# A change to a kernel

A Trainium2 kernel in Tile. Each change is traced through the code before it is run; then its result is given, and at the end why.

## The inputs

From the reference program:

~~~python
kernel_name = 'mk_conv_attn_hybrid_d4_conv_nhwc128_a96a21'
~~~

The reference program's inputs, by name, type and shape:

~~~text
x: float32 [4, 56, 56, 128]
L0_conv_ln1_w: float32 [128]
L0_conv_ln1_b: float32 [128]
L0_conv_w_qkv: float32 [128, 384]
L0_conv_b_qkv: float32 [384]
L0_conv_rpb: float32 [4, 49]
L0_conv_w_proj: float32 [128, 128]
L0_conv_b_proj: float32 [128]
L0_conv_ln2_w: float32 [128]
L0_conv_ln2_b: float32 [128]
L0_conv_w_fc1: float32 [128, 512]
L0_conv_b_fc1: float32 [512]
L0_conv_w_fc2: float32 [512, 128]
L0_conv_b_fc2: float32 [128]
L1_conv_Wf: float32 [128, 128]
L1_conv_bf: float32 [128]
L1_conv_Wi: float32 [128, 128]
L1_conv_bi: float32 [128]
L1_conv_Wd: float32 [128, 128]
L1_conv_bd: float32 [128]
L1_conv_A_real: float32 [64, 7, 7]
L1_conv_A_imag: float32 [64, 7, 7]
L1_conv_B_real: float32 [64, 7, 7]
L1_conv_B_imag: float32 [64, 7, 7]
L2_attn_Wq: float32 [128, 128]
L2_attn_bq: float32 [128]
L2_attn_Wk: float32 [128, 128]
L2_attn_bk: float32 [128]
L2_attn_Wv: float32 [128, 128]
L2_attn_bv: float32 [128]
L2_ffn_router_w: float32 [128, 8]
L2_ffn_router_b: float32 [8]
L2_ffn_expert_w: float32 [8, 128, 128]
L2_ffn_expert_b: float32 [8, 128]
L3_attn_rotation_params: float32 [16384]
L3_attn_entangle_params: float32 [16384]
L3_attn_Wq: float32 [128, 128]
L3_attn_Wk: float32 [128, 128]
L3_attn_Wv: float32 [128, 128]
L3_ffn_gate_w: float32 [64, 128]
L3_ffn_gate_b: float32 [64]
L3_ffn_weight1: float32 [64, 129, 512]
L3_ffn_weight2: float32 [64, 513, 128]
~~~

## The kernel

This version passes the check below. Parts that the changes do not touch are left out, as marked.

~~~python
from contextlib import ExitStack
import numpy as np
import concourse.bass as bass
import concourse.tile as tile
from concourse import mybir
from concourse.masks import make_identity
F32 = mybir.dt.float32
AF = mybir.ActivationFunctionType
ALU = mybir.AluOpType
AX = mybir.AxisListType
PSUM = bass.MemoryType.PSUM
DRAM = bass.MemoryType.DRAM
B, H, W, C = 4, 56, 56, 128
TOK = H * W
P = 2 * W
NT = TOK // P
GT = 4
NG = NT // GT
GW = GT * P
NH, HD = 4, 32
# ... lines 21 to 28 left out
HALF = TOK // 2
NE = 8
EC, HID, KT = 64, 512, 8
# ... lines 32 to 34 left out
LOTS = (2, 3)
# ... lines 36 to 39 left out
AHEAD = 3
# ... lines 41 to 43 left out
class Env:
# ... lines 45 to 92 left out
    def normalise(self, out, b, t, mv, rs):
        self.nc.vector.tensor_scalar(
            out, self.x[b][:, t, :], mv[:, t, 0:1], rs[:, t : t + 1], ALU.subtract, ALU.mult
        )
    def transposed(self, psum, xn):
        ps = psum.tile([128, 512], F32, tag="one", name="xT_ps")
# ... lines 99 to 101 left out
def neighbourhood_of_any_scores(env: Env):
    for b in range(1, B):
        env.fetch(b)
    with ExitStack() as ctx:
# ... lines 106 to 109 left out
        sp = ctx.enter_context(tc.tile_pool(name="a_small", bufs=2))
        wp = ctx.enter_context(tc.tile_pool(name="a_work", bufs=3))
        ps2 = ctx.enter_context(tc.tile_pool(name="a_ps2", bufs=2, space=PSUM))
        ps1 = ctx.enter_context(tc.tile_pool(name="a_ps1", bufs=4, space=PSUM))
# ... lines 114 to 156 left out
        for b in range(B):
            x = env.x[b]
            mv, rs = env.stats(sp, b)
            for g in range(NG):
                xn = wp.tile([P, GT, C], F32, tag="xn", name="xn")
                for j in range(GT):
                    env.normalise(xn[:, j, :], b, g * GT + j, mv, rs)
                ps = env.transposed(ps1, xn)
# ... lines 165 to 179 left out
                q_ps = ps1.tile([128, 512], F32, tag="one", name="q_ps")
# ... lines 181 to 186 left out
                k_ps = ps1.tile([128, 512], F32, tag="one", name="k_ps")
# ... lines 188 to 196 left out
            for u0 in range(0, WP // 2, 4):
                n = min(4, WP // 2 - u0)
                v_ps = ps1.tile([128, 4, C], F32, tag="one", name="v_ps")
# ... lines 200 to 208 left out
            def scores(t, pair, total):
                s_ps = ps2.tile([P, 2, 512], F32, tag="two", name="s_ps")
                for j in range(2):
                    n = 2 * pair + j
# ... lines 213 to 221 left out
                nc.vector.tensor_tensor(
                    s, s_ps[:, :, :KW], bias[:, 2 * pair : 2 * pair + 2, :], ALU.add
# ... lines 224 to 227 left out
                for j in range(2):
                    n = 2 * pair + j
# ... lines 230 to 237 left out
            def values(t, pair, e, o_ps):
                for j in range(2):
                    n = 2 * pair + j
                    eT_ps = ps1.tile([KC, 4, P], F32, tag="one", name="eT_ps")
# ... lines 242 to 265 left out
            def projected(t, o):
                oT_ps = ps1.tile([128, 512], F32, tag="one", name="oT_ps")
# ... lines 268 to 272 left out
                y_ps = ps1.tile([128, 512], F32, tag="one", name="y_ps")
# ... lines 274 to 276 left out
            steps = [(t, pair) for t in range(NT) for pair in range(2)]
            for i in range(len(steps) + 1):
                if i < len(steps):
                    t, pair = steps[i]
                    if pair == 0:
                        totals[t] = sp.tile([P, NH], F32, tag="total", name="total", bufs=3)
                    ahead[i] = scores(t, pair, totals[t])
                if i == 0:
                    continue
                t, pair = steps[i - 1]
                if pair == 0:
                    o_ps = ps1.tile([128, 512], F32, tag="one", name="o_ps")
                values(t, pair, ahead.pop(i - 1), o_ps)
                if pair == 0 and done is not None:
                    projected(*done)
                if pair == 1:
# ... lines 293 to 295 left out
            for g in range(NG):
                tiles = slice(g * GT, (g + 1) * GT)
                xn = wp.tile([P, GT, C], F32, tag="xn", name="xn")
                for j in range(GT):
                    env.normalise(xn[:, j, :], b, g * GT + j, mv, rs)
# ... lines 301 to 306 left out
                ps = env.transposed(ps1, xn)
# ... lines 308 to 310 left out
                for k in range(4):
                    h_ps = ps1.tile([128, 512], F32, tag="one", name="h_ps")
# ... lines 313 to 316 left out
                f_ps = ps1.tile([P, GT, C], F32, tag="one", name="f_ps")
# ... lines 318 to 327 left out
def head_norms(env, psum, pool, w, b_q, b_k, heads):
    nc = env.nc
    sq = pool.tile([128, 2 * C], F32, tag="sq", name="sq")
    nc.vector.tensor_tensor(sq, w[:, 0 : 2 * C], w[:, 0 : 2 * C], ALU.mult)
    part = pool.tile([128, 2 * NH], F32, tag="part", name="part")
    nc.vector.tensor_reduce(part, sq.rearrange("p (n d) -> p n d", d=HD), AX.X, ALU.add)
# ... lines 334 to 336 left out
    n_ps = psum.tile([128, 512], F32, tag="one", name="n_ps")
    nc.tensor.matmul(n_ps[:1, 0 : 2 * NH], env.ones[:, 0:1], part, start=True, stop=True)
# ... lines 339 to 343 left out
def neighbourhood_of_safe_scores(env: Env, f, first, others):
    with ExitStack() as ctx:
# ... lines 346 to 348 left out
        sp = ctx.enter_context(tc.tile_pool(name="n_small", bufs=3))
        wp = ctx.enter_context(tc.tile_pool(name="n_work", bufs=2))
        ps1 = ctx.enter_context(tc.tile_pool(name="n_ps1", bufs=2, space=PSUM))
# ... lines 352 to 373 left out
        for i in range(3):
            q = cp.tile([128, 8, WP], F32, tag=f"q{i}", name=f"q{i}")
            nc.gpsimd.memset(q, 0.0)
            q_pads.append(q)
        stripes = [(b, s) for b in range(B) for s in range(NG)]
# ... lines 379 to 381 left out
        held = [{} for _ in range(n)]
        statistics = [{} for _ in range(B)]
# ... lines 384 to 396 left out
        def ahead(i):
# ... lines 398 to 405 left out
            elif s == NG - 1:
                rs, off = roots(all_of["mv"], NT)
                for s2 in range(NG):
                    of = slice(s2 * GT, (s2 + 1) * GT)
                    held[b * NG + s2]["norm"] = rs[:, of], off[:, of]
# ... lines 411 to 423 left out
        def tokens(i):
            ps = env.transposed(ps1, held[i]["xn"])
            nc.scalar.copy(
                by_rows(xnT_all, i), ps.rearrange("p (r j c) -> p r j c", r=8, c=8)
            )
        def keys(i):
            k_ps = ps1.tile([128, 512], F32, tag="one", name="k_ps")
# ... lines 431 to 439 left out
        def queries(i):
            q_ps = ps1.tile([128, 512], F32, tag="one", name="q_ps")
# ... lines 442 to 450 left out
        def values(i):
            k0, k1, n = key_rows(i)
            held[i]["v"] = v = wp.tile([KB, NB, C], F32, tag="v", name="v", bufs=1)
            for j0 in range(0, NB, 4):
                m = min(4, NB - j0)
                v_ps = ps1.tile([KB, 4, C], F32, tag="one", name="v_ps")
# ... lines 457 to 494 left out
        def start_sums(i):
            s = stripes[i][1]
            for name, pad in (("d", pad_w), ("o", pad_v)):
                ps = pso.tile([128, 8, 64], F32, tag=name, name=f"{name}_ps")
                held[i][name] = ps
                if s in (0, NG - 1):
# ... lines 501 to 505 left out
                for side, c0 in enumerate((0, W - 3)):
                    nc.tensor.matmul(
                        ps[:, :, c0 : c0 + 3], pad, beside[:, side, :],
                        start=(side == 0), stop=False, skip_group_check=True,
                    )
        def add_blocks(i, half):
# ... lines 512 to 516 left out
            for j in range(j0, j1):
                c0, c1 = max(0, 8 * j - 3), min(W, 8 * j + 11)
                at = c0 - (8 * j - 3)
                for h in range(NH):
                    ch = slice(HD * h, HD * (h + 1))
                    nc.tensor.matmul(
                        o_ps[ch, :, c0:c1], v[:n, j, ch], e[:, h, j - j0, :, at : at + c1 - c0],
                        start=False, stop=(j == NB - 1), skip_group_check=True,
                    )
                for h in range(NH):
                    ch = slice(HD * h, HD * (h + 1))
                    nc.tensor.matmul(
                        d_ps[ch, :, c0:c1], env.ones[:n, 0:HD],
                        e[:, h, j - j0, :, at : at + c1 - c0],
# ... lines 531 to 536 left out
        def project(i):
            oT = held[i].pop("oT")
            held[i]["y"] = y_ps = ps1.tile([P, GT, C], F32, tag="one", name="y_ps")
# ... lines 540 to 557 left out
        def mlp_tokens(i):
            held[i]["zT"] = zT = wp.tile([128, GW], F32, tag="zT", name="zT", bufs=1)
            nc.scalar.copy(zT, env.transposed(ps1, held[i]["xn"]))
# ... lines 561 to 572 left out
        def mlp_out(i):
            h = held[i]["h"]
            held[i]["f"] = f_ps = ps1.tile([P, GT, C], F32, tag="one", name="f_ps")
# ... lines 576 to 588 left out
        def constants():
# ... lines 590 to 596 left out
        def late_constants():
            b_ps = ps1.tile([128, 512], F32, tag="one", name="b_ps")
            for k in range(4):
                nc.tensor.matmul(
                    b_ps[:, k : k + 1], w_fc1[:, k * 128 : (k + 1) * 128], ln2_b,
                    start=True, stop=True,
                )
            v_ps = ps1.tile([128, 512], F32, tag="one", name="bv_ps")
            nc.tensor.transpose(v_ps[:, :P], b_v, env.ident[:P, :P])
            b_vT = sp.tile([128, 1], F32, tag="b_vT", name="b_vT", bufs=1)
            nc.vector.tensor_copy(b_vT, v_ps[:, 0:1])
            nc.vector.tensor_tensor(b_fc1, b_fc1, b_ps[:, 0:4], ALU.add)
            nc.vector.tensor_scalar(w_fc1, w_fc1, ln2_w, None, ALU.mult)
# ... lines 610 to 625 stand in the diff
            nc.scalar.activation(one, env.ones[:, 0:1], func)
        with tc.manual_schedule(
            engines={mybir.EngineType.PE, mybir.EngineType.DVE, mybir.EngineType.Activation}
        ):
            ahead(0)
            xns = [normalised(0, held[0]["norm"])]
            ahead(1)
            xns.append(normalised(1, held[1]["norm"]))
            for i in range(2):
                held[i]["xn"] = xns[i]
                tokens(i)
                if i == 0:
                    constants()
# ... lines 639 to 642 left out
            for i in range(-1, n + 2):
                new, now, past, older = i + 1 < n, 0 <= i < n, 0 <= i - 1 < n, 0 <= i - 2
                more = i + 3 < n
                late = i > NG + 1
                if past:
                    held[i - 1]["xn"] = normalised(i - 1, held[i - 1]["norm"])
                if more:
# ... lines 650 to 654 left out
                fill(late, "some")
# ... lines 656 to 665 left out
                if more:
                    tokens(i + 3)
                if new:
                    weights(i + 1, 1)
                if more:
# ... lines 671 to 677 left out
                if i < 0:
                    late_constants()
                if past:
                    table(AF.Gelu)
                    mlp_hidden(i - 1)
                if now:
                    second_norm(i)
                if new:
                    start_sums(i + 1)
                    add_blocks(i + 1, 0)
                for _ in range(3):
                    if pending < n and pending <= i + NG + 4:
# ... lines 690 to 695 stand in the diff
    v = pool.tile([p, n], F32, tag="v_eps", name="v_eps")
    nc.vector.tensor_scalar(v, var, 1e-5, None, ALU.add)
    r = pool.tile([p, n], mybir.dt.int32, tag="guess", name="guess")
    nc.vector.tensor_scalar(r, v.bitcast(mybir.dt.int32), 1, None, ALU.logical_shift_right)
    nc.vector.tensor_tensor(r, env.magic[:p, :n], r, ALU.subtract)
    y = r.bitcast(F32)
    t = pool.tile([p, n], F32, tag="newton", name="newton")
    for i in range(3):
        nc.vector.tensor_tensor(t, y, y, ALU.mult)
        nc.vector.scalar_tensor_tensor(t, t, -0.5, v, ALU.mult, ALU.mult)
        out = y if into is None or i < 2 else into
        nc.vector.scalar_tensor_tensor(out, t, 1.5, y, ALU.add, ALU.mult)
    return out
class Flow:
    def __init__(self, env, ctx, inner=None):
        tc = env.tc
        self.psum = ctx.enter_context(tc.tile_pool(name="f_ps", bufs=3, space=PSUM))
        self.ps_scores = ctx.enter_context(tc.tile_pool(name="f_ps_s", bufs=3, space=PSUM))
        self.ps_sums = ctx.enter_context(tc.tile_pool(name="f_ps_o", bufs=2, space=PSUM))
        self.const = (inner or ctx).enter_context(tc.tile_pool(name="f_const", bufs=1))
        self.small = (inner or ctx).enter_context(tc.tile_pool(name="f_small", bufs=2))
        self.work = (inner or ctx).enter_context(tc.tile_pool(name="f_work", bufs=2))
    def one(self, shape, name):
        return self.psum.tile(shape, F32, tag="one", name=name)
def norms(env, small, b):
    nc = env.nc
    out = {}
    def group(g):
        if g == 0:
            out["st"] = small.tile([P, NT, 6], F32, tag="ln_st", name="ln_st")
            out["mv"] = small.tile([P, NT, 2], F32, tag="ln_mv", name="ln_mv")
        for t in range(g * GT, (g + 1) * GT):
            nc.vector.bn_stats(out["st"][:, t, :], env.x[b][:, t, :])
            nc.vector.bn_aggr(out["mv"][:, t, :], out["st"][:, t, :])
    def root():
        mv = out["mv"]
        out["rs"] = rs = inverse_root(env, small, mv[:, :, 1])
# ... lines 733 to 742 stand in the diff
        self.env, self.is_late = env, late
        nc = env.nc
        cp = ctx.enter_context(env.tc.tile_pool(name="s_const", bufs=1, side="right"))
        self.gates_w = cp.tile([128, 3, C], F32, tag="gates_w", name="gates_w")
        self.gates_b = cp.tile([128, 4, 2], F32, tag="gates_b", name="gates_b")
        self.late = cp.tile([128, 1], F32, tag="late", name="late")
        self.group = cp.tile([128, C], F32, tag="group", name="group")
        self.tiny = cp.tile([128, 1], F32, tag="tiny", name="tiny")
        nc.gpsimd.memset(self.tiny, 1e-8)
        self.fa = cp.tile([128, 3, HALF], F32, tag="fa", name="fa")
        self.fb = cp.tile([128, 2, HALF], F32, tag="fb", name="fb")
        self.fa2 = self.fa[:, 2, :]
        self.taps = cp.tile([WAVES, 2, 2, C2], F32, tag="taps", name="taps")
# ... lines 756 to 762 stand in the diff
        nc.sync.dma_start(self.gates_b, ins["gates_b"])
        nc.sync.dma_start(self.group, ins["groups"])
        nc.sync.dma_start(self.late, ins["L0_conv_b_fc2"].unsqueeze(1))
        def constants():
            nc.vector.tensor_scalar(
                self.gates_b[:, 0, :], self.gates_b[:, 0, :], 2.0, None, ALU.add
            )
            nc.vector.tensor_scalar(self.group, self.group, 1.0 / (TOK * GC), None, ALU.mult)
            nc.vector.tensor_scalar(
                self.taps[64:WAVES, :, 1, :], self.taps[64:WAVES, :, 1, :], -1.0, None, ALU.mult
            )
            if not self.is_late:
                nc.vector.memset(self.late, 0.0)
# ... lines 776 to 778 left out
        def products(c0):
            cols = slice(c0, c0 + n)
            nc.sync.dma_start(
                waves, ins["waves"].rearrange("w (k t) -> w k t", k=2)[:, :, cols]
            )
            for i, out in enumerate((self.fa[:, 0:2], self.fb)):
                f_ps = psum.tile([128, 2, n], F32, tag="one", name="f_ps")
                for j in range(2):
                    for k, side in enumerate(self.SIDES):
                        nc.tensor.matmul(
                            f_ps[side, j, :], self.taps[:, i, j, :], waves[:, k, :],
                            start=True, stop=True,
                        )
                nc.scalar.copy(out[:, :, cols], f_ps)
            nc.scalar.activation(self.fa2[:, cols], self.fa[:, 0, cols], AF.Square)
            nc.scalar.activation(mag, self.fa[:, 1, cols], AF.Square)
        def squared(c0):
            fa2 = self.fa2[:, c0 : c0 + n]
            nc.vector.tensor_tensor(fa2, fa2, mag, ALU.add)
        def magnitudes(c0):
            fa2 = self.fa2[:, c0 : c0 + n]
            nc.scalar.activation(mag, fa2, AF.Sqrt, bias=self.tiny)
            nc.scalar.activation(gain, mag, AF.Sigmoid)
        def scaled(c0):
            fa, fa2 = self.fa[:, 0:2, c0 : c0 + n], self.fa2[:, c0 : c0 + n]
            nc.vector.tensor_scalar(mag, mag, 1e-8, None, ALU.add)
            nc.vector.reciprocal(mag, mag)
            nc.vector.scalar_tensor_tensor(gain, gain, 0.95, mag, ALU.mult, ALU.mult)
            nc.vector.tensor_tensor(
                fa, fa, gain.unsqueeze(1).to_broadcast([128, 2, n]), ALU.mult
# ... lines 809 to 820 stand in the diff
        def over_group(sums):
            ps = psum.tile([128, 512], F32, tag="one", name="g_ps")
            n = sums.shape[1]
            nc.tensor.matmul(ps[:, :n], self.group, sums, start=True, stop=True)
            out = sp.tile([128, 1], F32, tag="mean", name="mean", bufs=4)
            nc.vector.tensor_reduce(out, ps[:, :n], AX.X, ALU.add)
            return out
        def tokens(g):
            if g == 0:
                held["sums"] = sp.tile([128, NG], F32, tag="sums", name="sums")
            nc.scalar.activation(
                xT[:, g * GW : (g + 1) * GW],
                env.transposed(psum, x[:, g * GT : (g + 1) * GT, :]),
                AF.Identity,
                bias=self.late,
                accum_out=held["sums"][:, g : g + 1],
            )
        def mean():
            held["mean"] = over_group(held["sums"])
            held["minus"] = sp.tile([128, 1], F32, tag="minus", name="minus")
            nc.vector.tensor_scalar(held["minus"], held["mean"], -1.0, None, ALU.mult)
            held["squares"] = sp.tile([128, NG], F32, tag="squares", name="squares")
        def squares(g):
            scratch = self.parts[:, 0:2, :].rearrange("p r n -> p (r n)")
            nc.scalar.activation(
                scratch, xT[:, g * GW : (g + 1) * GW], AF.Square,
                bias=held["minus"], accum_out=held["squares"][:, g : g + 1],
            )
        def root():
            held["root"] = inverse_root(env, sp, over_group(held["squares"]))
        def normalise(k):
            part = xT[:, k * HALF // 2 : (k + 1) * HALF // 2]
            nc.vector.tensor_scalar(
                part, part, held["mean"], held["root"], ALU.subtract, ALU.mult
            )
        def unit(t0):
            n = UT * P
            cols = slice(t0 * P, t0 * P + n)
            places = {
                "forget": (0, 2), "h": (2, 4), "let_in": (4, 6), "delta": (6, 8), "td": (4, 8),
                "e": (8, 10), "sq": (8, 10), "one_e": (10, 12), "xs": (16, 18), "ab": (10, 12),
                "p1": (12, 14), "p2": (14, 16), "gd": (12, 16), "pq": (16, 18),
                "d2": (18, 19), "t2": (19, 20), "sq2": (20, 21), "kk": (18, 19), "rest": (19, 20),
# ... lines 864 to 867 left out
            def products(a, c):
                nc.vector.tensor_tensor(v["p1"], twice(a[:, 0]), c, ALU.mult)
                nc.vector.tensor_tensor(v["p2"], twice(a[:, 1]), c, ALU.mult)
            def complex_sum(out):
                p1, p2 = v["p1"], v["p2"]
                nc.vector.tensor_tensor(out[:, 0], p1[:, 0], p2[:, 1], ALU.subtract)
                nc.vector.tensor_tensor(out[:, 1], p1[:, 1], p2[:, 0], ALU.add)
            def gate(i, out, func):
                g_ps = psum.tile([128, 2, n], F32, tag="one", name="g_ps")
                for r in range(2):
                    for k, side in enumerate(sides):
                        at = k * HALF + t0 * P
# ... lines 880 to 885 left out
                        out[:, r], g_ps[:, r], func, bias=self.gates_b[:, i, r : r + 1]
                    )
            def delta():
                gate(2, v["delta"], AF.Identity)
                e = v["e"]
                nc.scalar.activation(e, v["delta"], AF.Abs)
                nc.scalar.activation(e, e, AF.Exp, scale=-1.0)
                nc.scalar.activation(v["one_e"], e, AF.Identity, bias=env.ones[:, 0:1])
            def turned():
                for r, part in enumerate(sides):
                    for k, side in enumerate(sides):
                        at = k * HALF + t0 * P
                        nc.scalar.copy(v["xs"][side, r, :], xT[part, at : at + n])
# ... lines 899 to 905 stand in the diff
                nc.vector.tensor_tensor(e, e, one_e, ALU.add)
            def source_gate():
                h, e = v["h"], v["e"]
                nc.vector.scalar_tensor_tensor(e, e, 0.1, v["let_in"], ALU.mult, ALU.mult)
                nc.vector.tensor_tensor(h, h, e, ALU.mult)
            def parts(*at):
                i, j = at
                return self.parts[:, i : j + 1 : j - i, :]
            def traces():
                td, forget = v["td"], v["forget"]
                nc.vector.tensor_tensor(td[:, 0], forget[:, 0], forget[:, 1], ALU.add)
                nc.vector.tensor_tensor(td[:, 1], forget[:, 0], forget[:, 1], ALU.mult)
                nc.vector.tensor_tensor(td[:, 0:2], td[:, 0:2], self.fa[:, 0::2, cols], ALU.mult)
            def fourths():
                td, t2, ab = v["td"], v["t2"], v["ab"]
                at = places["sq"][0], places["d2"][0]
                nc.vector.tensor_tensor(parts(*at), td[:, 0:2], td[:, 0:2], ALU.mult)
                nc.vector.scalar_tensor_tensor(
                    t2[:, 0], td[:, 1], -2.0, v["sq"][:, 0], ALU.mult, ALU.add
# ... lines 925 to 927 left out
            def fourths_trace():
# ... lines 929 to 935 left out
                nc.vector.tensor_tensor(v["sq"][:, 1], td[:, 2], td[:, 2], ALU.mult)
            def sums():
                td, sq, gd = v["td"], v["sq"], v["gd"]
                ts, ds = td[:, 0::2], td[:, 1::2]
                nc.vector.scalar_tensor_tensor(gd[:, 1::2], ts, 1.0, ds, ALU.add, ALU.mult)
                nc.vector.tensor_tensor(sq, sq, ds, ALU.subtract)
                nc.vector.scalar_tensor_tensor(gd[:, 0::2], sq, 1.0, ts, ALU.add, ALU.add)
            def sums_of_fourths():
# ... lines 944 to 949 left out
                nc.vector.scalar_tensor_tensor(
                    v["rest"][:, 0], gd[:, 1], -1.0, ab[:, 0], ALU.add, ALU.mult
                )
            def product_of_sums():
# ... lines 954 to 958 left out
            def pair():
                td, pq, rest = v["td"], v["pq"], v["rest"]
                nc.vector.tensor_tensor(rest[:, 0], td[:, 0], rest[:, 0], ALU.subtract)
                nc.vector.tensor_tensor(pq[:, 0], pq[:, 0], rest[:, 0], ALU.add)
# ... lines 963 to 966 left out
            def result():
                h, mh, pq = v["h"], v["sq"], v["pq"]
                nc.vector.tensor_tensor(mh, mh, v["forget"], ALU.mult)
                nc.vector.tensor_tensor(mh, mh, twice(pq[:, 0]), ALU.mult)
            def result_sum():
                h, mh, pq = v["h"], v["sq"], v["pq"]
# ... lines 973 to 979 left out
            def turned_back():
                back["y"] = y_ps = psum.tile([P, UT, 2, C], F32, tag="one", name="y_ps")
                for r in range(2):
                    for t in range(UT):
                        nc.tensor.transpose(
                            y_ps[:, t, r, :], v["h"][:, r, t * P : (t + 1) * P], env.ident
                        )
            def added():
                for r in range(2):
                    into = x.rearrange("p (k t) c -> p k t c", k=2)[:, :, t0 : t0 + UT, sides[r]]
                    nc.vector.tensor_tensor(
                        into,
                        into,
                        back["y"][:, :, r, :].rearrange("p t (k c) -> p k t c", k=2),
# ... lines 994 to 1028 stand in the diff
    def __init__(self, env, ctx, flow):
        self.env, self.flow = env, flow
        nc, ins = env.nc, env.ins
        cp = ctx.enter_context(env.tc.tile_pool(name="m_const", bufs=1, side="right"))
        self.big = ctx.enter_context(env.tc.tile_pool(name="m_big", bufs=1, side="right"))
        self.small = ctx.enter_context(env.tc.tile_pool(name="m_small", bufs=1, side="right"))
        self.experts = env.load(cp, "experts", ins["L2_ffn_expert_w"].rearrange("e d c -> d e c"))
        self.expert_b = env.load(cp, "expert_b", ins["L2_ffn_expert_b"])
        self.router = env.load(cp, "router", ins["L2_ffn_router_w"])
        self.router_b = env.row(cp, "router_b", ins["L2_ffn_router_b"])
        self.early = cp.tile([P, NE], F32, tag="early", name="early")
        for i in range(NE):
            nc.gpsimd.memset(self.early[:, i : i + 1], float(NE - i))
    def pieces(self, b):
# ... lines 1043 to 1049 left out
        def likeliest(p):
# ... lines 1051 to 1054 left out
            nc.vector.tensor_tensor(
                at, at, self.early.unsqueeze(1).to_broadcast(full), ALU.mult
            )
            first = sp.tile([P, NT], F32, tag="first", name="first")
            nc.vector.tensor_reduce(first, at, AX.X, ALU.max)
            nc.vector.tensor_tensor(at, at, over_experts(first), ALU.is_equal)
            return at
        def tokens(g):
            if g == 0:
                held["xnT"] = self.big.tile([128, TOK], F32, tag="xnT", name="xnT")
            xn = flow.work.tile([P, GT, C], F32, tag="xn", name="xn")
            for j in range(GT):
                t = g * GT + j
                nc.vector.tensor_scalar(
                    xn[:, j, :], x[:, t, :], norm["mv"][:, t, 0:1], norm["rs"][:, t : t + 1],
                    ALU.subtract, ALU.mult,
                )
            nc.vector.tensor_copy(
                held["xnT"][:, g * GW : (g + 1) * GW], env.transposed(flow.psum, xn)
            )
# ... lines 1075 to 1095 left out
        def top():
            p = held["p"]
            held["top"] = first = likeliest(p)
            rest = sp.tile(full, F32, tag="rest", name="rest")
            nc.vector.scalar_tensor_tensor(rest, first, -2.0, p, ALU.mult, ALU.add)
            held["rest"] = rest
        def gates():
            p, first = held["p"], held["top"]
            second = likeliest(held["rest"])
            held["gate"] = gate = sp.tile(full, F32, tag="gate", name="gate")
            nc.vector.tensor_tensor(gate, first, second, ALU.add)
# ... lines 1107 to 1142 left out
        out = take + [lambda g=g: tokens(g) for g in range(NG)] + [logits, top, gates]
        for g in range(NG):
            out.append(lambda g=g: biases(g))
            for t in range(g * GT, (g + 1) * GT):
                for e0 in range(0, NE, 4):
                    out.append(lambda t=t, e0=e0: some(t, e0))
        return out
class Attention:
    def __init__(self, env, ctx, flow, soft):
# ... lines 1152 to 1157 left out
        cp, ps = flow.const, flow.psum
        self.w_out = {}
        if soft is not None:
# ... lines 1161 to 1163 left out
    def kernel_weights(self):
        env, cp, ps, held = self.env, self.flow.const, self.flow.psum, {}
# ... lines 1166 to 1181 left out
    def prepare(self, kind, b, norm, g):
# ... lines 1183 to 1190 left out
        env.evacuate(self.xnT[:, g * GW : (g + 1) * GW], env.transposed(flow.psum, xn))
# ... lines 1192 to 1196 left out
        for k in tiles:
            parts.setdefault(key_tile(k)[1], []).append(k)
# ... lines 1199 to 1272 left out
    def run(self, mains, first, background, trail):
        nc, flow = self.env.nc, self.flow
        steps = [(i, g, k) for i in range(len(mains)) for g in range(NG) for k in range(NK)]
        z, ahead, sums, done = {}, [], None, None
        norm, following = first, None
        def begin(i, g):
            z[i, g] = self.queries(mains[i][0], g)
        for g in range(NG):
            self.prepare(*mains[0], norm, g)
            if g == 0:
                begin(0, 0)
        early = AHEAD + 6
        for at in range(-AHEAD, len(steps)):
            if 0 < at + early < len(steps) and steps[at + early][2] == 0:
                begin(*steps[at + early][:2])
            if at + AHEAD < len(steps):
                i, g, k = steps[at + AHEAD]
                ahead.append(self.weights(*mains[i], z[i, g], k))
# ... lines 1291 to 1294 left out
            if (g, k) == (0, 0):
                pieces, following, after = background(i)
                count, spent = len(pieces), 0
                tails = trail(i)
            if k == 0:
                sums = flow.ps_sums.tile([128, 512], F32, tag="o", name="o_ps")
            n = key_tile(k)[1]
            nc.tensor.matmul(
                sums[:, :GW], self.keep[:n, k, :], ahead.pop(0), start=(k == 0), stop=(k == NK - 1)
            )
            if k == 2 and done is not None:
                self.finish(*done)
            if tails is not None and g > 0 and k in TRAIL:
                tails[g - 1][TRAIL.index(k)]()
            if k == NK - 1:
                done = kind, b, g, sums
            while spent < count and spent < count * (g * NK + k + 1) // ((NG - 1) * NK):
                pieces[spent]()
                spent += 1
            if (g, k) == (NG - 2, NK - 1):
                after()
            if g == NG - 1 and i + 1 < len(mains):
                for g2 in range(NG):
# ... lines 1318 to 1320 left out
        if tails is not None:
            run_all(tails[NG - 1])
# ... lines 1323 to 1325 left out
def centred(env, pool, name, src):
    t = env.load(pool, name, src)
    mean = pool.tile([src.shape[0], 1], F32, tag="row_mean", name="row_mean")
    env.nc.vector.tensor_reduce(mean, t, AX.X, ALU.add)
    env.nc.vector.tensor_scalar(mean, mean, 1.0 / C, None, ALU.mult)
    env.nc.vector.tensor_scalar(t, t, mean, None, ALU.subtract)
    return t
def product(env, pool, psum, name, a, c, scale=1.0):
    ps = psum.tile([128, 512], F32, tag="one", name="w_ps")
# ... lines 1335 to 1339 left out
def value_weights(env, pool, psum, w, bias=None):
    nc = env.nc
    w_v = centred(env, pool, "w_v", w)
    ps = psum.tile([128, 512], F32, tag="one", name="w_ps")
# ... lines 1344 to 1346 left out
    if bias is None:
# ... lines 1348 to 1352 left out
class ExpertChoice:
    def __init__(self, env, ctx, flow):
# ... lines 1355 to 1375 left out
        self.small = ctx.enter_context(env.tc.tile_pool(name="e_small", bufs=2, side="right"))
# ... lines 1377 to 1381 left out
    def pieces(self, b):
# ... lines 1383 to 1388 left out
        def tokens(g):
            if g == 0:
                for name, n in (("st", 6), ("mv", 2)):
                    held[name] = sp.tile([P, NT, n], F32, tag=f"ln_{name}", name=f"ln_{name}")
                held["rs"] = sp.tile([P, NT], F32, tag="c_rs", name="c_rs")
                held["best"] = sp.tile([2 * EC, NG * KT], F32, tag="best", name="best")
            st, mv, rs = held["st"], held["mv"], held["rs"]
            tiles = slice(g * GT, (g + 1) * GT)
            for t in range(g * GT, (g + 1) * GT):
                nc.vector.bn_stats(st[:, t, :], x[:, t, :])
                nc.vector.bn_aggr(mv[:, t, :], st[:, t, :])
            nc.vector.tensor_copy(rs[:, tiles], inverse_root(env, sp, mv[:, tiles, 1]))
            held["xn"] = xn = self.work.tile([P, GT, C], F32, tag="xn", name="xn")
            for j in range(GT):
                t = g * GT + j
                nc.vector.tensor_scalar(
                    xn[:, j, :], x[:, t, :], mv[:, t, 0:1], rs[:, t : t + 1],
                    ALU.subtract, ALU.mult,
                )
        def turned(g):
            held["zT"] = zT = self.work.tile([128, GW], F32, tag="zT", name="zT")
            nc.vector.tensor_copy(zT, env.transposed(flow.psum, held["xn"]))
# ... lines 1411 to 1457 left out
        def pooled():
            p = held["pooled"]
            mean = sp.tile([2 * EC, 1], F32, tag="c_mean", name="c_mean")[rows]
            nc.vector.tensor_reduce(mean, p, AX.X, ALU.add)
            nc.vector.tensor_scalar(mean, mean, 1.0 / C, None, ALU.mult)
            nc.vector.tensor_scalar(p, p, mean, inverse, ALU.subtract, ALU.mult)
# ... lines 1464 to 1468 left out
        groups = [
            [lambda g=g: tokens(g), lambda g=g: turned(g), lambda g=g: logits(g)]
            for g in range(NG)
        ]
        rest = [choose]
        for g in range(NG):
            rest += [lambda g=g: weighed(g), lambda g=g: pool(g), lambda g=g: gather(g)]
        return groups, rest + [pooled]
    def experts(self, ctx, pools):
        env, nc, flow = self.env, self.env.nc, self.flow
        self.late = ctx.enter_context(env.tc.tile_pool(name="e_late", bufs=2))
        self.outs = [
            self.late.tile([2 * EC, C], F32, tag=f"out{i}", name=f"out{i}", bufs=1) for i in range(2)
# ... lines 1482 to 1485 left out
        def first(q):
            h_ps = flow.one([128, 512], "h_ps")
            for i in range(ET):
                at = (ET * q + i) * B
                nc.tensor.matmul(
                    h_ps[32 * i : 32 * (i + 1), :], self.pooledT[:, at : at + 32],
                    self.lots[q][:, 0, i, :], start=True, stop=True,
                )
            h[q] = self.late.tile([128, HID], F32, tag="c_h", name="c_h")
            nc.scalar.copy(h[q], h_ps)
        def turned(q):
# ... lines 1497 to 1499 left out
            g[q] = self.late.tile([128, HC, ET, 32], F32, tag="c_g", name="c_g")
# ... lines 1501 to 1508 left out
        def second(q):
# ... lines 1510 to 1517 left out
            found = self.late.tile([128, C], F32, tag="found", name="found")
# ... lines 1519 to 1523 left out
        for q in range(NQ + 2):
            if q < NQ:
                first(q)
            if 0 < q <= NQ:
                turned(q - 1)
# ... lines 1529 to 1533 left out
    def scatter(self):
        env, nc, flow = self.env, self.env.nc, self.flow
        for pair in range(2):
            out = self.outs[pair]
            bias = self.late.tile([2 * EC, C], F32, tag="c_bias", name="c_bias")
            nc.vector.tensor_scalar(bias, self.bias2, self.inverse[pair], None, ALU.mult)
            nc.vector.scalar_tensor_tensor(
                out, out, self.inverse[pair], bias, ALU.mult, ALU.add
            )
            for g in range(NG):
# ... lines 1544 to 1548 left out
                for j in range(GT):
                    t = g * GT + j
                    for half in range(2):
                        rows = slice(half * EC, (half + 1) * EC)
                        nc.tensor.matmul(
                            ys[half][:, j, :], self.taken[pair][rows, t * P : (t + 1) * P],
                            out[rows], start=True, stop=True,
                        )
                for half in range(2):
                    b = 2 * pair + half
# ... lines 1559 to 1563 left out
def neighbour_tables(rpb):
# ... lines 1565 to 1577 left out
    return {
        "rpb_bands": bands.reshape(2, KB, NH, 8, QC),
        "rpb_heads": np.repeat(rpb.T, HD, axis=1),
        "outside": out.reshape(K7 * K7, NG, GW)[:, [0, NG - 1]].astype(np.float32),
# ... lines 1582 to 1596 left out
def normalised_transposed(env, xnT, b, small, work, psum, keep=None):
    mv, rs = env.stats(small, b)
    for g in range(NG):
        tiles = slice(g * GT, (g + 1) * GT)
        xn = work.tile([P, GT, C], F32, tag="xn", name="xn") if keep is None else keep[:, tiles, :]
        for j in range(GT):
            env.normalise(xn[:, j, :], b, g * GT + j, mv, rs)
        env.evacuate(xnT[:, g * GW : (g + 1) * GW], env.transposed(psum, xn))
def transposed_weights(env, pool, psum, name, src):
    t = env.load(pool, f"{name}_rows", src)
    ps = psum.tile([128, 512], F32, tag="one", name="w_ps")
# ... lines 1608 to 1611 left out
def softmax_of_any_scores(env: Env):
    with ExitStack() as ctx:
# ... lines 1614 to 1616 left out
        sp = ctx.enter_context(tc.tile_pool(name="g_small", bufs=2))
        wp = ctx.enter_context(tc.tile_pool(name="g_work", bufs=2))
        ps1 = ctx.enter_context(tc.tile_pool(name="g_ps1", bufs=6, space=PSUM))
        pso = ctx.enter_context(tc.tile_pool(name="g_pso", bufs=2, space=PSUM))
        w_q = transposed_weights(env, cp, ps1, "w_q", ins["L2_attn_Wq"])
        w_k = transposed_weights(env, cp, ps1, "w_k", ins["L2_attn_Wk"])
        w_v = transposed_weights(env, cp, ps1, "w_v", ins["L2_attn_Wv"])
# ... lines 1624 to 1627 left out
        for b in range(B):
            x = env.x[b]
            xnT = bp.tile([128, TOK], F32, tag="xnT", name="xnT")
            normalised_transposed(env, xnT, b, sp, wp, ps1)
# ... lines 1632 to 1634 left out
            for g in range(NG):
                cols = slice(g * GW, (g + 1) * GW)
                q_ps = ps1.tile([128, 512], F32, tag="one", name="q_ps")
                nc.tensor.matmul(q_ps[:, :GW], w_q, xnT[:, cols], start=True, stop=True)
                nc.scalar.activation(qT[:, cols], q_ps[:, :GW], AF.Identity, bias=b_q)
                k_ps = ps1.tile([128, 512], F32, tag="one", name="k_ps")
                nc.tensor.matmul(k_ps[:, :GW], w_k, xnT[:, cols], start=True, stop=True)
                nc.scalar.activation(kT[:, cols], k_ps[:, :GW], AF.Identity, bias=b_k)
                v_ps = ps1.tile([P, GT, C], F32, tag="one", name="v_ps")
# ... lines 1644 to 1654 left out
            def scores(t):
                s = wp.tile([P, NG, GW], F32, tag="s", name="s")
                most = sp.tile([P, NG], F32, tag="most", name="most")
                for g in range(NG):
                    s_ps = ps1.tile([128, 512], F32, tag="one", name="s_ps")
# ... lines 1660 to 1681 left out
            def values(t, e, inverse):
                o_ps = pso.tile([P, C], F32, tag="o", name="o_ps")
                for g in range(NG):
                    eT_ps = ps1.tile([P, GT, P], F32, tag="one", name="eT_ps")
# ... lines 1686 to 1703 left out
def laid_out(inputs):
# ... lines 1705 to 1719 left out
    a.update(neighbour_tables(a["L0_conv_rpb"]))
# ... lines 1721 to 1733 left out
def folded_weights(env: Env, ctx):
# ... lines 1735 to 1747 left out
    with (
        tc.tile_pool(name="w_setup", bufs=1) as up,
        tc.tile_pool(name="w_ps", bufs=2, space=PSUM) as ps,
    ):
# ... lines 1752 to 1785 left out
        env.fetch(0, NG)
        nc.vector.tensor_tensor(rpb, rpb, rpb, ALU.mult)
        nc.vector.tensor_reduce(norms2[:, 4 * NH : 5 * NH], rpb, AX.X, ALU.add)
        sq = up.tile([128, C], F32, tag="sq2", name="sq2")
        part = up.tile([128, 2], F32, tag="part2", name="part2")
        nc.vector.tensor_tensor(sq, z_w, z_w, ALU.mult)
        nc.vector.tensor_reduce(part[:, 0:1], sq, AX.X, ALU.add)
        nc.vector.tensor_tensor(part[:, 1:2], z_b, z_b, ALU.mult)
        n_ps = ps.tile([128, 512], F32, tag="one", name="n_ps")
        nc.tensor.matmul(n_ps[:1, :2], env.ones[:, 0:1], part, start=True, stop=True)
# ... lines 1796 to 1806 left out
        last = bound[:, NH:]
        nc.vector.scalar_tensor_tensor(
            last, norms2[:, 5 * NH : 5 * NH + 1], C**0.5, norms2[:, 5 * NH + 1 :],
            ALU.mult, ALU.add,
        )
        nc.vector.tensor_scalar(last, last, C**0.5, None, ALU.mult)
        most = up.tile([1, 1], F32, tag="most", name="most")
        nc.vector.tensor_reduce(most, bound, AX.X, ALU.max)
        nc.vector.tensor_scalar(most, most, SAFE, None, ALU.is_le)
        nc.vector.tensor_copy(safe, most)
    return f, soft, nc.values_load(safe, min_val=0, max_val=1)
def run_all(pieces):
    for piece in pieces:
        piece()
def layers_of_safe_scores(env: Env, f, soft):
    with ExitStack() as ctx:
        tc = env.tc
# ... lines 1824 to 1833 stand in the diff
        attention = Attention(env, inner, flow, soft)
        def both(pieces, b):
            more, out = norms(env, flow.small, b)
            return pieces + more, out
        mains = [(kind, b) for kind in "sk" for b in range(B)]
        held = {}
        def background(i):
            if i < B - 1:
                pieces = recurrence.pieces(i + 1, flow.psum)
                if i == 0:
                    pieces = pieces + attention.kernel_weights()
                pieces, out = both(pieces, i + 1)
                return pieces, out, (to_mixture if i == B - 2 else lambda: None)
            b = i - (B - 1)
            pieces, out = [], None
            if b < B:
                pieces = held["mixture"].pieces(b)
            if b > 1:
                groups, rest = held["choice"].pieces(b - 2)
                pieces = pieces + sum(groups, []) + rest
            if b < B:
                pieces, out = both(pieces, b)
            return pieces, out, (to_weights if b == B - 1 else lambda: None)
# ... lines 1857 to 1860 left out
        def to_weights():
            mixing.close()
            held["lots"] = right.enter_context(
                tc.tile_pool(name="e_lots", bufs=LOTS[0], side="right")
            )
            held["choice"].weights(held["lots"], range(LOTS[0]))
        def trail(i):
            if i < len(mains) - 1:
                return None
            groups, held["rest"] = held["choice"].pieces(B - 1)
            return groups
        attention.run(mains, first["out"], background, trail)
        inner.close()
        choice = held["choice"]
        more = right.enter_context(tc.tile_pool(name="e_more", bufs=LOTS[1], side="right"))
        choice.weights(more, range(LOTS[0], LOTS[0] + LOTS[1]))
        run_all(held["rest"])
        choice.experts(ctx, [(held["lots"], LOTS[0]), (more, LOTS[1])])
        choice.scatter()
        right.close()
def layers_of_any_scores(env: Env):
    neighbourhood_of_any_scores(env)
    with ExitStack() as ctx:
        recurrence = Recurrence(env, ctx, False)
        psum = ctx.enter_context(env.tc.tile_pool(name="s_ps", bufs=4, space=PSUM))
        run_all(recurrence.transforms(psum))
        for b in range(B):
            run_all(recurrence.pieces(b, psum))
    softmax_of_any_scores(env)
    with ExitStack() as ctx:
        with ExitStack() as inner:
            flow = Flow(env, ctx, inner)
            attention = Attention(env, inner, flow, None)
            run_all(attention.kernel_weights())
            mixture = Mixture(env, inner, flow)
            for b in range(B):
                run_all(mixture.pieces(b))
            pieces, first = norms(env, flow.small, 0)
            run_all(pieces)
            attention.run(
                [("k", b) for b in range(B)],
                first,
# ... lines 1903 to 1908 left out
        for b in range(B):
            groups, rest = choice.pieces(b)
            run_all(sum(groups, []) + rest)
# ... lines 1912 to 1935 left out
~~~

## The check

Each version is built for the chip and then run in the instruction-level simulator with its race detector on. The run must end, and the outputs must be finite and agree with the reference within bounds. A version can fail by a data race, a semaphore race, a deadlock, NaN or inf, wrong values, a read of memory that it has not written, or a refusal by the build. The simulator fills memory that was never written with NaN and refuses most reads of bytes that still belong to an earlier tile. Tile gives a tile its slot at its first write; tiles of one tag take their slots in the order in which the code first writes them, while other ready work may be reordered; a deadlock over slots is found when the kernel is built.

## Change 1, to the kernel above

~~~diff
--- before.py
+++ after.py
@@ -610,16 +610,21 @@
             p_ps = ps1.tile([128, 512], F32, tag="one", name="bp_ps")
             nc.tensor.matmul(p_ps[:1, :C], b_vT, w_proj, start=True, stop=True)
             nc.vector.tensor_tensor(b_proj, b_proj, p_ps[:1, :C], ALU.add)
-        queues = [[first(ps1), NG + 3, 0, 0], [others(ps1), n - NG - 2, 0, 0]]
+        alone, long = set(), set()
+        queues = [
+            [first(ps1, alone, long), NG + 1, 0, 0], [others(ps1, alone, long), n - NG - 2, 0, 0]
+        ]
         def fill(late, part):
             queue = queues[late]
             pieces, places, at, spent = queue
             due = min(len(pieces), len(pieces) * (at + 1) // places)
             if part == "some":
                 due = min(due, spent + 2)
-            while spent < due and (part == "all" or getattr(pieces[spent], "alone", False)):
+            while spent < due and (part == "all" or pieces[spent] in alone):
                 pieces[spent]()
                 spent += 1
+                if pieces[spent - 1] in long:
+                    break
             queue[2:] = at + (part == "all"), spent
         def table(func):
             one = sp.tile([128, 1], F32, tag="one", name="one", bufs=1)
@@ -690,6 +695,9 @@
                         ahead(pending)
                         pending += 1
                 fill(late, "all")
+                if i == NG + 1:
+                    run_all(queues[0][0][queues[0][3] :])
+            run_all(queues[1][0][queues[1][3] :])
 def inverse_root(env, pool, var, into=None):
     nc = env.nc
     p, n = var.shape
@@ -733,10 +741,7 @@
         out["off"] = off = small.tile([P, NT], F32, tag="ln_off", name="ln_off")
         nc.vector.scalar_tensor_tensor(off, mv[:, :, 0], -1.0, rs, ALU.mult, ALU.mult)
         nc.vector.tensor_scalar(off, off, 1.0, None, ALU.add)
-    return [alone(lambda g=g: group(g)) for g in range(NG)] + [root], out
-def alone(piece):
-    piece.alone = True
-    return piece
+    return [lambda g=g: group(g) for g in range(NG)] + [root], out
 class Recurrence:
     SIDES = [slice(i * C2, (i + 1) * C2) for i in range(2)]
     def __init__(self, env, ctx, late):
@@ -756,7 +761,7 @@
         self.xT = cp.tile([128, TOK], F32, tag="xT", name="xT")
         self.parts = cp.tile([128, 21, UT * P], F32, tag="parts", name="parts")
         self.small = ctx.enter_context(env.tc.tile_pool(name="s_small", bufs=2, side="right"))
-    def transforms(self, psum):
+    def transforms(self, psum, alone=set(), long=set()):
         nc, ins, n = self.env.nc, self.env.ins, HALF // 8
         nc.sync.dma_start(self.taps, ins["taps"])
         nc.sync.dma_start(self.gates_w, ins["gates_w"])
@@ -809,12 +814,16 @@
             )
             nc.vector.tensor_tensor(gain, gain, gain, ALU.mult)
             nc.vector.tensor_tensor(fa2, fa2, gain, ALU.mult)
-        return [constants] + [
-            lambda c0=c0, step=step: step(c0)
-            for c0 in range(0, HALF, n)
-            for step in (products, squared, magnitudes, scaled)
-        ]
-    def pieces(self, b, psum):
+        out = [constants]
+        for c0 in range(0, HALF, n):
+            for step in (products, squared, magnitudes, scaled):
+                out.append(lambda c0=c0, step=step: step(c0))
+                if step in (squared, scaled):
+                    alone.add(out[-1])
+                if step is magnitudes:
+                    long.add(out[-1])
+        return out
+    def pieces(self, b, psum, alone=set(), long=set()):
         env, nc, sides = self.env, self.env.nc, self.SIDES
         sp, x, xT = self.small, env.x[b], self.xT
         held = {}
@@ -899,7 +908,8 @@
             def softplus():
                 e, one_e = v["e"], v["one_e"]
                 nc.vector.scalar_tensor_tensor(e, one_e, -1.0, e, ALU.add, ALU.subtract)
-                nc.scalar.activation(one_e, one_e, AF.Ln)
+            def logarithm():
+                nc.scalar.activation(v["one_e"], v["one_e"], AF.Ln)
             def softplus_sum():
                 e, one_e, d = v["e"], v["one_e"], v["delta"]
                 nc.vector.scalar_tensor_tensor(e, d, 0.0, e, ALU.max, ALU.subtract)
@@ -994,35 +1004,35 @@
                         ALU.add,
                     )
             fa, fb = self.fa[:, 0:2, cols], self.fb[:, :, cols]
-            on_vector = [
-                alone(piece) for piece in (
-                    source_gate, traces, fourths, fourths_trace, sums, sums_of_fourths,
-                    product_of_sums, pair,
-                    lambda: products(fa, v["h"]),
-                    lambda: (complex_sum(v["sq"]), result()),
-                    result_sum,
-                )
-            ]
             gates = [
                 delta,
                 lambda: gate(0, v["forget"], AF.Sigmoid),
                 lambda: gate(1, v["let_in"], AF.Sigmoid),
+                turned,
             ]
-            middle = [
-                turned,
-                alone(lambda: products(fb, v["xs"])),
-                softplus,
-                alone(lambda: complex_sum(v["h"])),
-                alone(softplus_sum),
+            early = [lambda: products(fb, v["xs"]), softplus]
+            late = [
+                softplus_sum, source_gate, traces, fourths, fourths_trace, sums, sums_of_fourths,
+                product_of_sums, pair,
+                lambda: products(fa, v["h"]),
+                lambda: (complex_sum(v["sq"]), result()),
+                result_sum,
             ]
-            return gates, middle + on_vector, [turned_back, alone(added)]
-        out = [lambda g=g: tokens(g) for g in range(NG)] + [mean]
-        out += [lambda g=g: squares(g) for g in range(NG)] + [root]
-        out += [alone(lambda k=k: normalise(k)) for k in range(4)]
+            source = lambda: complex_sum(v["h"])
+            end = [turned_back, added]
+            long.add(turned)
+            alone.update(early + [source, added] + late)
+            return gates + early, [source, logarithm] + late, end
+        out = [lambda g=g: tokens(g) for g in range(NG)]
+        long.add(out[-1])
+        out += [mean] + [lambda g=g: squares(g) for g in range(NG)]
+        long.add(out[-1])
+        out += [root] + [lambda k=k: normalise(k) for k in range(4)]
+        alone.update(out[-4:])
         last = []
         for t0 in range(0, NT // 2, UT):
-            gates, middle, end = unit(t0)
-            out += gates + last + middle
+            begin, rest, end = unit(t0)
+            out += begin + last + rest
             last = end
         return out + last
 class Mixture:
@@ -1824,10 +1834,11 @@
         right, mixing = ExitStack(), ExitStack()
         recurrence = Recurrence(env, right, True)
         first = {}
-        def others(psum):
+        def others(psum, alone, long):
             more, out = norms(env, recurrence.small, 0)
             first.update(out=out)
-            return recurrence.pieces(0, psum) + more
+            alone.update(more)
+            return recurrence.pieces(0, psum, alone, long) + more
         neighbourhood_of_safe_scores(env, f, recurrence.transforms, others)
         inner = ctx.enter_context(ExitStack())
         flow = Flow(env, ctx, inner)
~~~

### Trace

1. The diff, in order.
 - `fill`: sets `alone` and `long` replace function attributes. Queue 0 gets `NG + 1` places in place of `NG + 3`, and the loop breaks after a long piece.
 - Loop end: two `run_all` calls drain queue 0 at `i == NG + 1` and queue 1 after the loop.
 - `norms`: plain lambdas, and the module function `alone` is removed.
 - `transforms`: two parameters with set defaults; the pieces keep their order, `squared` and `scaled` are marked alone, and `magnitudes` is marked long.
 - `softplus` is split, with the `Ln` moving into `logarithm`.
 - `unit`: the list is reordered. `turned`, `products(fb, xs)` and `softplus` now precede the previous unit's `turned_back` and `added`. `Ln` follows `complex_sum(v["h"])`.
 - `others` takes the sets. No new tile, tag, shape or pool is added.

2. Names. `first` is `recurrence.transforms`, called as `first(ps1, alone, long)`, which matches `(self, psum, alone, long)`. `others(ps1, alone, long)` matches its new definition. Lambdas and nested functions are hashable, so `pieces[spent] in alone` tests identity. `unit` only calls methods on `alone` and `long`, so the closure resolves to the parameters of `pieces`. Its local list `late` is distinct from `self.late`. Other callers, such as `recurrence.pieces(i + 1, flow.psum)`, use the shared defaults, which only collect objects and are never tested there. The printed lines hold no remaining call of the removed `alone`; left-out lines cannot be checked.

3. Does queue 0 finish before queue 1 reads `fa` and `fb`? `NG = 28 / 4 = 7` and n = 28 stripes. `late = i > NG + 1`, so queue 0 serves i = -1..8. `transforms` gives 1 + 8·4 = 33 pieces, with long ones at indices 3, 7, ..., 31. Due counts are 33(at+1)//8 = 4, 8, 12, 16, 20, 24, 28, 33.
 - at = 0: pieces 0..3, break, spent 4.
 - at = 1: "some" runs 4 (`scaled`) and stops at `products`; "all" runs 5, 6, 7.
 - at = 7: "some" runs 28, "all" runs 29..31.
 - at = 8 (i = 7): the due count clips to 33, and 32 runs in "some".

 At i = 8 the drain slices from `queues[0][3]`, which `queue[2:] = at + ..., spent` has kept at 33, so it is empty. All of `fa` and `fb` is written before i = 9.

4. In `transforms`, can `scaled` running in an earlier slot meet the next `products` over `mag` and `gain`? List order is kept: `scaled(c0)` always precedes `products(c0 + n)`, which rewrites `mag`. Program order is therefore the old one, and the tracked dependencies give the DVE/ACT waits. `f_ps` is allocated and evacuated within one piece.

5. Queue 1: does it finish, and where do the breaks fall? The value of UT is left out; `y_ps` of `[P, UT, 2, C]` in one bank suggests 2, so 7 units. Counts: 7 tokens, mean, 7 squares, root, 4 normalise = 20. Each unit has 6 begin pieces, 14 rest and 2 end, 22 in all: 154. `norms` adds 8, making 182. Due is 182(at+1)//19: 9, 19, 28, 38, 47, 57, ..., 172, 182, over i = 9..29, which is 21 trips.
 - at = 0: 0..6, break after the last `tokens`. at = 1: 7..14, break. at = 2: 15..23, break after `turned`.
 - at = 4: "some" runs 38, 39; "all" runs 40..43, break. at = 5: "some" runs 44, 45; "all" runs 46..56.
 - at = 17: "some" runs 154, 155; "all" runs 156..171. at = 18: 172..181.

 The queue ends at i = 27. Even under another UT, the final `run_all`, placed after the loop at the `for` level, would emit whatever remains. `first["out"]` is thus filled before `attention.run` reads it.

6. PSUM slots: can `y_ps` stay open across stages while other stages take the two `"one"` slots of `ps1`? `turned_back` is not alone, so it runs only in "all". Its indices are 46, 68, 90, 112, 134, 156, 172. Index 46 would have been the last piece due at count 47, but the break after 43 moves it to at = 5, where 47 (`added`) follows in the same fill. The others: 68 with 69 at at = 7, 90 with 91 at at = 10, 112 with 113 at at = 12, 134 with 135 at at = 14, 156 with 157 at at = 17, 172 with 173 at at = 18. Each `y_ps` is written and drained inside one fill, so no slot cycle opens. Gate tiles are evacuated inside `gate`.

7. The reorder: does any early piece overwrite what `turned_back` of the previous unit still reads? It reads `v["h"]`, rows 2:4 of `parts`. The begin pieces write delta 6:8, e 8:10, one_e 10:12, forget 0:2, let_in 4:6, xs 16:18, and p1/p2 12:16. None covers 2:4. The first write of h is `source`, `complex_sum(v["h"])`, listed after `last`. That closes the overwrite for the regular sequence.

8. Do the begin pieces destroy other live values of the previous unit? `pq` (16:18) is last used in `result` and `result_sum`, `gd` (12:16) in the sums, and `sq` (8:10) in `result` and possibly the left-out tail of `result_sum`. All are in the previous unit's `rest`, emitted before the next begin. `added` reads only PSUM and `x`; `turned` reads `xT`, which `normalise` finished earlier. Disjoint.

9. The `Ln` split. `softplus` reads `one_e` and `e` and writes `e`; `logarithm` then rewrites `one_e` in place; `softplus_sum` adds it. Between them come `turned_back`, `added` and `complex_sum(h)`, which reads p1/p2. `ab` shares 10:12, but its producers lie after `softplus_sum`. The same values result. The `activation` is SBUF to SBUF on ACT, as before. The Trainium skill's ScalarE page says an activation absent from the active table set gives garbage, but that the back end places a load before each activation needing one, so moving `Ln` costs at most time.

10. Does batch 0's recurrence read `x[0]` too early? Queue 1 still starts at i = 9. Stripe 6 is the `older` stage at i = 8. The norms root, newly alone, stands after its seven groups in the list and uses only DVE, so `mv` is complete.

11. Forecast: the version should pass. The riskiest new access is the next unit's early `products` and `turned` writing `parts` before the previous `h` is transposed. It is closed by the row ranges (12:16, 16:18 against 2:4) and by `out += begin + last + rest`. What remains is the left-out code around the two `ps1` slots.

Verdict before the run: it passes the check (chance of passing: 90 in 100).

### Result

The version passed the check.

## Why change 1 passed

A near version produced NaN or inf:

~~~text
NonfiniteError: parts_224 has 3 nonfinite elements, 0.010463169642857142%
~~~

From that version to this one:

~~~diff
--- before.py
+++ after.py
@@ -613,5 +613,5 @@
         alone, long = set(), set()
         queues = [
-            [first(ps1, alone, long), NG + 3, 0, 0], [others(ps1, alone, long), n - NG - 2, 0, 0]
+            [first(ps1, alone, long), NG + 1, 0, 0], [others(ps1, alone, long), n - NG - 2, 0, 0]
         ]
         def fill(late, part):
@@ -696,6 +696,7 @@
                         pending += 1
                 fill(late, "all")
-            for pieces, _, _, spent in queues:
-                run_all(pieces[spent:])
+                if i == NG + 1:
+                    run_all(queues[0][0][queues[0][3] :])
+            run_all(queues[1][0][queues[1][3] :])
 def inverse_root(env, pool, var, into=None):
     nc = env.nc
~~~

The risk is the last `scaled`, which rescales the final 196 columns of `fa` and `fa2` before batch 0's recurrence reads them. `transforms` yields 33 pieces, and `fill` now breaks after every `magnitudes`, so a due count of 33 does not mean that 33 pieces ran.

In the near version `NG + 3` gave 10 places. At at = 9 (i = 8), the queue's last visit, piece 28 runs under "some" and 29, 30, 31 under "all". The break after 31 leaves piece 32. `late = i > NG + 1` never returns to queue 0 before the loop ends, so its drain after the loop ran `scaled` behind batch 0's units. The last unit (columns 1344 to 1567) then used unscaled `fa` and `fa2` in 1372 to 1567. `parts_224` has 3 nonfinite elements; the message names no instruction. Its percentage gives 28672 elements, which is 128 × 224.

With `NG + 1` places the due count reaches 33 at at = 7, and piece 32 runs at at = 8, i = 7. The drain at `i == NG + 1` is then empty, a backstop before i = 9. Whether either edit alone suffices was not run. The rule comes from the code: tracked dependencies follow emission order, so a producer emitted after its reader leaves the reader with the old value.

On a chip. No chip run of this version is shown, and a pass in the simulator leaves that open.

The trace in hindsight. The forecast was right. Step 3 decided it: it counted queue 0 with the break included and found piece 32 at i = 7, with an empty drain at i = 8, which is the fault of the near version. The recount confirms dues 4, 8, 12, 16, 20, 24, 28, 33, and for queue 1 182 pieces ending at i = 27. Step 5's UT of 2 was an inference from the shape of `y_ps`; the element count in the near version's message agrees with 224 columns. Step 11 left the omitted code around the two `ps1` slots open; the pass settles that for the simulator. Step 11 ranked the `parts` overlap as riskiest, though the near run failed at the queue's tail.

To carry over. When a paced work queue gains an early break, run its last visits by hand: check that every producer piece is emitted before the first consumer in the next queue, and that any drain stands before that consumer too.
